# A change to a kernel

A Trainium2 kernel in Tile. Each change is traced through the code before it is run; then its result is given, and at the end why.

## The inputs

From the reference program:

~~~python
kernel_name = 'mk_flamingo_gated_d2_seqx_r4_4506b8'
~~~

The reference program's inputs, by name, type and shape:

~~~text
x: float32 [8, 512, 256]
ctx_512: float32 [8, 512, 128]
g_xattn: float32 [2]
g_ffn: float32 [2]
L0_xattn_Wk: float32 [256, 256]
L0_xattn_bk: float32 [256]
L0_xattn_Wq: float32 [256, 256]
L0_xattn_bq: float32 [256]
L0_xattn_Wv: float32 [256, 256]
L0_xattn_bv: float32 [256]
L0_xattn_Wck: float32 [128, 256]
L0_xattn_bck: float32 [256]
L0_xattn_Wcq: float32 [256, 256]
L0_xattn_bcq: float32 [256]
L0_xattn_Wcv: float32 [128, 256]
L0_xattn_bcv: float32 [256]
L0_xattn_Wp: float32 [256, 256]
L0_xattn_bp: float32 [256]
L0_ffn_W1: float32 [1024, 256]
L0_ffn_b1: float32 [1024]
L0_ffn_W2: float32 [256, 1024]
L0_ffn_b2: float32 [256]
L1_xattn_ln1_g: float32 [256]
L1_xattn_ln1_b: float32 [256]
L1_xattn_ln2_g: float32 [256]
L1_xattn_ln2_b: float32 [256]
L1_xattn_a1_wq: float32 [16, 256, 32]
L1_xattn_a1_wk: float32 [16, 256, 32]
L1_xattn_a1_wv: float32 [16, 256, 32]
L1_xattn_a1_li1_w: float32 [512, 256]
L1_xattn_a1_li1_b: float32 [256]
L1_xattn_a1_lnx_g: float32 [256]
L1_xattn_a1_lnx_b: float32 [256]
L1_xattn_a1_lny_g: float32 [256]
L1_xattn_a1_lny_b: float32 [256]
L1_xattn_a1_ln3_g: float32 [256]
L1_xattn_a1_ln3_b: float32 [256]
L1_xattn_a1_li2_w: float32 [256, 1024]
L1_xattn_a1_li2_b: float32 [1024]
L1_xattn_a1_li3_w: float32 [1024, 256]
L1_xattn_a1_li3_b: float32 [256]
L1_xattn_a2_wq: float32 [16, 256, 32]
L1_xattn_a2_wk: float32 [16, 128, 32]
L1_xattn_a2_wv: float32 [16, 128, 32]
L1_xattn_a2_li1_w: float32 [512, 256]
L1_xattn_a2_li1_b: float32 [256]
L1_xattn_a2_lnx_g: float32 [256]
L1_xattn_a2_lnx_b: float32 [256]
L1_xattn_a2_lny_g: float32 [128]
L1_xattn_a2_lny_b: float32 [128]
L1_xattn_a2_ln3_g: float32 [256]
L1_xattn_a2_ln3_b: float32 [256]
L1_xattn_a2_li2_w: float32 [256, 1024]
L1_xattn_a2_li2_b: float32 [1024]
L1_xattn_a2_li3_w: float32 [1024, 256]
L1_xattn_a2_li3_b: float32 [256]
L1_ffn_w1: float32 [1024, 256]
L1_ffn_conv_w: float32 [1024, 1, 3]
L1_ffn_conv_b: float32 [1024]
L1_ffn_w2: float32 [256, 1024]
~~~

## The kernel

This version passes the check below. Parts that the changes do not touch are left out, as marked.

~~~python
from contextlib import ExitStack
import concourse.bass as bass
import concourse.tile as tile
from concourse import mybir, bass_isa
from concourse.masks import make_identity
from concourse._compat import with_exitstack
F32 = mybir.dt.float32
BF16 = mybir.dt.bfloat16
AF = mybir.ActivationFunctionType
ALU = mybir.AluOpType
AX = mybir.AxisListType
PSUM = bass.MemoryType.PSUM
P = 128
B, T, C, CC = 8, 512, 256, 128
H = 16
NT = T // P
NB = B * NT
FF = 1024
NF = FF // P
# ... lines 20 to 25 stand in the diff
    ("a1_ln3_g", 2), ("a1_ln3_b", 2), ("a1_li2_b", 8),
    ("a2_lnx_g", 2), ("a2_lnx_b", 2), ("a2_lny_g", 1), ("a2_lny_b", 1),
    ("a2_ln3_g", 2), ("a2_ln3_b", 2), ("a2_li2_b", 8),
    ("conv_w", 24), ("conv_b", 8),
]
_ROWS_0 = ["bv", "bcv", "bp", "b2"]
_ROWS_1 = ["ln1_g", "ln1_b", "ln2_g", "ln2_b", "a1_li1_b", "a1_li3_b", "a2_li1_b", "a2_li3_b"]
_W_0 = [("wck", 512), ("wk", 1024), ("wcv", 256), ("wv", 512), ("wq", 1024), ("wcq", 1024), ("wp", 512)]
_W_A1 = [("wv", 1024), ("wq", 1024), ("wk", 1024), ("li1", 1024), ("li2", 2048), ("li3", 2048)]
_W_A2 = [("wk", 512), ("wv", 512), ("wq", 1024), ("li1", 1024), ("li2", 2048), ("li3", 2048)]
def _places(spec):
    at, out = 0, {}
    for name, n in spec:
        out[name] = (at, at + n)
        at += n
    return out, at
# ... lines 42 to 53 stand in the diff
        nc.scalar.dma_start(self.cols, ins["cols"])
        self.gate = keep.tile([P, 4], F32, name="gate")
        nc.scalar.dma_start(self.gate, ins["gates"].partition_broadcast(P))
        nc.scalar.activation(self.gate, self.gate, AF.Tanh)
        self.rows0 = keep.tile([P, len(_ROWS_0), C], F32, name="rows0")
        nc.scalar.dma_start(self.rows0, ins["rows0"].partition_broadcast(P))
        self.ident = keep.tile([P, P], F32, name="ident")
        make_identity(nc, self.ident)
        self.cmask = keep.tile([P, P], F32, name="cmask")
        nc.gpsimd.memset(self.cmask, 0.0)
        nc.gpsimd.affine_select(
            out=self.cmask, in_=self.cmask, compare_op=ALU.is_ge, fill=NEG,
            base=0, pattern=[[-1, P]], channel_multiplier=1,
        )
        self.mhalf = keep.tile([P, NT], F32, name="mhalf")
        nc.vector.memset(self.mhalf, -0.5)
        self.magic = keep.tile([P, 1], F32, name="magic")
        nc.vector.memset(self.magic, MAGIC)
# ... lines 72 to 77 stand in the diff
    def col(self, name, i=0):
        a = self.col_at[name][0] + i
        return self.cols[:, a : a + 1]
    def row0(self, name):
        return self.rows0[:, _ROWS_0.index(name), :]
    def bank(self):
        return self.m1.tile([P, T], F32, tag="m1", name="ps1")
    def ln_stats(self, x, mv, rstd):
        nc = self.nc
        n = x.shape[1]
        st = self.small.tile([P, NT, 6], F32, tag="bnst", name="bnst")
        ve = self.small.tile([P, NT], F32, tag="ve", name="ve")
        for i in range(n):
            nc.vector.bn_stats(st[:, i, :], x[:, i, :])
            nc.vector.bn_aggr(mv[:, i, :], st[:, i, :])
        nc.gpsimd.tensor_scalar(ve[:, :n], mv[:, :, 1], EPS, None, ALU.add)
        nc.gpsimd.tensor_tensor(rstd, ve[:, :n], self.mhalf[:, :n], ALU.pow)
    def ln(self, x, out):
        mv = self.small.tile([P, NT, 2], F32, tag="mv", name="mv")
        rstd = self.small.tile([P, NT], F32, tag="rstd", name="rstd")
        self.ln_stats(x, mv, rstd)
        self.normalize(x, out, mv, rstd)
    def normalize(self, x, out, mv, rstd):
        for i in range(x.shape[1]):
            self.nc.vector.tensor_scalar(
                out[:, i, :], x[:, i, :], mv[:, i, 0:1], rstd[:, i : i + 1],
                ALU.subtract, ALU.mult,
            )
    def transposed(self, z, evacuate):
        for c in range(z.shape[2] // P):
            ps = self.bank()
# ... lines 109 to 112 left out
            evacuate(c, ps)
    def project(self, w, xT, lo, n):
        ps = self.bank()
        nch = xT.shape[1]
        for c in range(nch):
            self.nc.tensor.matmul(
                ps[:n, :], w[:, c, lo : lo + n], xT[:, c, :], start=(c == 0), stop=(c == nch - 1)
            )
        return ps
    def attend(self, QT, KT, V, D, mode):
        nc, small = self.nc, self.small
        causal, strict = mode == "causal", mode == "strict"
        ov = self.bank()[:, : NT * 4 * D].rearrange("p (q j d) -> p q j d", q=NT, j=4)
        sums = small.tile([P, NT, 4], F32, tag="sums", name="sums")
        nmax = small.tile([P, NT, 4], F32, tag="nmax", name="nmax")
        for qt in range(NT):
            nk = (qt + 1) * P if causal else T
            blocks = range(qt + 1) if causal else range(qt, NT) if strict else range(NT)
            diag = slice(qt * P, (qt + 1) * P)
            for jp in range(2):
                ps = self.st.tile([P, 2, T], F32, tag="st", name="ps_s")
# ... lines 134 to 147 left out
                for jj in range(2):
                    j = 2 * jp + jj
                    nc.scalar.activation(
                        pe[:, jj, :nk], ps[:, jj, :nk], AF.Exp,
                        bias=nmax[:, qt, j : j + 1], accum_out=sums[:, qt, j : j + 1],
                    )
                if strict:
                    nc.gpsimd.affine_select(
                        out=pe[:, :, diag], in_=pe[:, :, diag], compare_op=ALU.is_gt, fill=0.0,
                        base=0, pattern=[[0, 2], [1, P]], channel_multiplier=-1,
                    )
                for jj in range(2):
# ... lines 160 to 165 left out
                    pt = self.work.tile([P, T], F32, tag="pt", name="pt", bufs=4)
# ... lines 167 to 179 left out
    def layer0_xattn(self, w8pool):
        nc, tc, ins = self.nc, self.tc, self.ins
        with (
            tc.tile_pool(name="w0", bufs=1) as wpool,
            tc.tile_pool(name="stage0", bufs=2) as stage,
# ... lines 185 to 208 left out
                xnT = work.tile([P, 2, T], F32, tag="xnT", name="xnT")
# ... lines 210 to 229 left out
                        QT = work.tile([P, T], F32, tag="QT", name="QT", bufs=4)
                        KT = work.tile([P, T], F32, tag="KT", name="KT", bufs=4)
# ... lines 232 to 272 left out
        nc, small = self.nc, self.small
# ... lines 274 to 280 left out
        sc, rs, lo, hi = one("sc"), one("rs"), one("lo"), one("hi")
# ... lines 282 to 293 left out
        nc, small = self.nc, self.small
        n = src.shape[1]
        w = stage.tile([P, n], F32, tag="wst", name=f"{name}_f")
# ... lines 297 to 310 left out
        nc.scalar.activation(w, w, AF.Identity, scale=rs, bias=self.magic)
# ... lines 312 to 314 left out
    def layer0_ffn(self):
        nc, tc, ins, small = self.nc, self.tc, self.ins, self.small
        with tc.tile_pool(name="w1", bufs=1) as wpool, tc.tile_pool(name="work1", bufs=2) as work:
# ... lines 318 to 327 left out
            with tc.tile_pool(name="hbuf", bufs=1) as hbuf:
                hT = hbuf.tile([P, B, NF, T], F32, name="hT")
# ... lines 330 to 380 left out
    def heads(self, pre, w, xnT, ynT, vt, mode):
        nc, work = self.nc, self.work
        o = work.tile([P, NT, 2 * C], F32, tag="o", name="o", bufs=1)
        for g in range(4):
            QT = work.tile([P, T], F32, tag="QT", name="QT", bufs=2)
            KT = work.tile([P, T], F32, tag="KT", name="KT", bufs=2)
            nc.scalar.mul(QT, self.project(w["wq"], xnT, g * P, P), 32.0 ** -0.5)
            nc.vector.tensor_copy(KT, self.project(w["wk"], ynT, g * P, P))
            ov, rec = self.attend(
                QT, KT, lambda kt, j: vt[:, kt, (4 * g + j) * 32 : (4 * g + j + 1) * 32], 32, mode
            )
            nc.vector.tensor_tensor(
                o[:, :, g * P : (g + 1) * P].rearrange("p q (j d) -> p q j d", j=4),
                ov, rec, ALU.mult,
            )
        oT = work.tile([P, 4, T], F32, tag="hT", name="oT", bufs=1)
        self.transposed(o, lambda c, ps: nc.scalar.copy(oT[:, c, :], ps))
        return oT
    def new_recs(self, pool):
        pass
    def close_recs(self, layer):
        pass
    def block(self, pre, w, xres, yT_src, mode, out):
        nc, work = self.nc, self.work
        z = work.tile([P, NT, C], F32, tag="z", name="z", bufs=1)
        self.ln(xres, z)
        xnT = work.tile([P, 2, T], F32, tag="xnT", name="xnT", bufs=1)
        ynT = yT_src
        if ynT is None:
            ynT = work.tile([P, 2, T], F32, tag="ynT", name="ynT", bufs=1)
        def evacuate(c, ps):
            nc.scalar.activation(
                xnT[:, c, :], ps, AF.Identity,
                scale=self.col(f"{pre}_lnx_g", c), bias=self.col(f"{pre}_lnx_b", c),
            )
            if yT_src is None:
                nc.vector.tensor_scalar(
                    ynT[:, c, :], ps, self.col(f"{pre}_lny_g", c), self.col(f"{pre}_lny_b", c),
                    ALU.mult, ALU.add,
                )
        self.transposed(z, evacuate)
        nch = ynT.shape[1]
        vt = work.tile([P, NT, 2 * C], F32, tag="vt", name="vt", bufs=1)
        for kt in range(NT):
# ... lines 425 to 431 left out
        oT = self.heads(pre, w, xnT, ynT, vt, mode)
        xo = work.tile([P, NT, C], F32, tag="xo", name="xo", bufs=1)
        b1, b3 = self.row1v(f"{pre}_li1_b"), self.row1v(f"{pre}_li3_b")
        for qt in range(NT):
# ... lines 436 to 443 left out
        z3 = work.tile([P, NT, C], F32, tag="z", name="z3", bufs=1)
        self.ln(xo, z3)
        x3T = work.tile([P, 2, T], F32, tag="xnT", name="x3T", bufs=1)
# ... lines 447 to 453 left out
        hT = work.tile([P, NF, T], F32, tag="hT", name="hT", bufs=1)
# ... lines 455 to 457 left out
        for qt in range(NT):
# ... lines 459 to 466 left out
    def row1v(self, name):
        return self.rows1[:, _ROWS_1.index(name), :]
# ... lines 469 to 471 left out
        shape = [P, NT, C]
# ... lines 473 to 477 left out
        nc, tc, ins = self.nc, self.tc, self.ins
        with tc.tile_pool(name="w2", bufs=1) as wpool, tc.tile_pool(name="work2", bufs=1) as work:
# ... lines 480 to 492 left out
            self.rows1 = wpool.tile([P, len(_ROWS_1), C], F32, name="rows1")
# ... lines 494 to 496 left out
                ctx = work.tile([P, NT, CC], F32, tag="ctx", name="ctx", bufs=1)
# ... lines 498 to 523 left out
        nc, small = self.nc, self.small
        n = src.shape[1]
        w = stage.tile([P, n], F32, tag="wst", name=f"{name}_f")
        nc.sync.dma_start(w, src)
        m = small.tile([P, 1], F32, tag="wm", name="wm")
        nc.vector.tensor_reduce(m, w, AX.X, ALU.add, apply_absolute_value=True)
# ... lines 530 to 544 left out
        ps = self.bank()
# ... lines 546 to 551 left out
    def layer1_ffn(self):
        nc, tc, ins, small = self.nc, self.tc, self.ins, self.small
        with tc.tile_pool(name="wt", bufs=1) as wpool, tc.tile_pool(name="work3", bufs=2) as work:
            with tc.tile_pool(name="stage3", bufs=2) as stage:
                w1, u1 = self.weights_ternary(wpool, stage, ins["f1_w1"], "t1")
                w2, u2 = self.weights_ternary(wpool, stage, ins["f1_w2"], "t2")
            w1 = w1.rearrange("p (c f) -> p c f", c=2)
            w2 = w2.rearrange("p (f c) -> p f c", f=NF)
# ... lines 560 to 564 left out
            for b in range(B):
                xb = self.x[:, b * NT : (b + 1) * NT, :]
# ... lines 567 to 587 left out
                for f in range(NF):
                    hp = hps[(b * NF + f) % len(hps)]
                    ps = self.project(w1, xq, f * P, P)
                    nc.vector.tensor_tensor(hp[:, 1 : T + 1], ps, ur, ALU.mult)
                    a = work.tile([P, T], F32, tag="a", name="a")
                    nc.scalar.activation(
                        a, hp[:, 0:T], AF.Identity,
                        scale=self.col("conv_w", 3 * f), bias=self.col("conv_b", f),
                    )
                    for k in (1, 2):
                        nc.vector.scalar_tensor_tensor(
                            a, hp[:, k : k + T], self.col("conv_w", 3 * f + k), a,
                            ALU.mult, ALU.add,
# ... lines 601 to 606 left out
                ps = self.bank()
# ... lines 608 to 611 left out
                m = small.tile([P, NT], F32, tag="am", name="am2")
                sc = small.tile([P, NT], F32, tag="asc", name="asc2")
                un = small.tile([P, NT], F32, tag="aun", name="aun2")
# ... lines 615 to 617 left out
                nc.scalar.copy(sr, self.as_row(sc))
                nc.vector.tensor_tensor(
                    h, h, sr.unsqueeze(1).to_broadcast([P, NF, T]), ALU.mult
                )
                hq = work.tile([P, NF, T], BF16, tag="hq", name="hq")
                nc.vector.tensor_scalar(hq, h, MAGIC, MAGIC, ALU.add, ALU.subtract)
                k = small.tile([P, NT], F32, tag="ak", name="ak")
                nc.vector.tensor_scalar(k, un, u2, self.gate[:, 3:4], ALU.mult, ALU.mult)
                for i in range(NT):
                    ps = self.bank()
                    for f in range(NF):
                        nc.tensor.matmul(
                            ps[:, :C], hq[:, f, i * P : (i + 1) * P], w2[:, f, :],
                            start=(f == 0), stop=(f == NF - 1),
                        )
                    o = work.tile([P, C], F32, tag="o", name="o", bufs=3)
                    nc.vector.scalar_tensor_tensor(
                        o, ps[:, :C], k[:, i : i + 1], xb[:, i, :], ALU.mult, ALU.add
# ... lines 636 to 648 stand in the diff
        self.recs = pool.tile([P, B * 8, 16], F32, name="recs")
        self.n_recs = 0
    def next_rec(self):
        r = self.recs[:, self.n_recs, :]
        self.n_recs += 1
        return r
    def close_recs(self, layer):
        nc, e = self.nc, self.ext[:, 2 * layer : 2 * layer + 2]
        assert self.n_recs == B * 8
        nc.vector.tensor_reduce(e[:, 0:1], self.recs, AX.XY, ALU.max)
        nc.vector.tensor_reduce(e[:, 1:2], self.recs, AX.XY, ALU.min, negate=True)
    def flag(self, pool):
        nc = self.nc
        a = pool.tile([P, 4], F32, name="fl_a")
        nc.gpsimd.partition_all_reduce(a, self.ext, P, bass_isa.ReduceOp.max)
        m = pool.tile([P, 2], F32, name="fl_m")
        nc.vector.tensor_tensor(m, a[:, 0:2], a[:, 2:4], ALU.max)
        bad = pool.tile([P, 2], F32, name="fl_b")
        nc.vector.tensor_scalar(bad[:, 0:1], m[:, 0:1], 1e30, None, ALU.is_gt)
# ... lines 668 to 723 stand in the diff
                inst.ins, self.last_pe.ins.name,
                mybir.DependencyInfo(mybir.DependencyClass.NoSync, mybir.DependencyReason.DATA),
                reason="woven order",
            )
        self.last_pe = inst
    def mm(self, out, lhsT, rhs, start=True, stop=True):
        self.pe(self.nc.tensor.matmul(out, lhsT, rhs, start=start, stop=stop, skip_group_check=True))
    def tp(self, out, in_):
        self.pe(self.nc.tensor.transpose(out, in_, self.ident))
    def proj(self, w, xT, lo):
        ps = self.bank()
        nch = xT.shape[1]
# ... lines 736 to 754 stand in the diff
            tc.tile_pool(name="w0", bufs=1) as wpool,
            tc.tile_pool(name="work0", bufs=2) as work,
            tc.tile_pool(name="stage0", bufs=1) as stage,
            tc.tile_pool(name="st0", bufs=3, space=PSUM) as self.st,
            tc.tile_pool(name="ov0", bufs=1, space=PSUM) as self.ovp,
            tc.tile_pool(name="m0", bufs=1, space=PSUM) as self.m1,
        ):
            self.work, self.stage, self.w8pool = work, stage, w8pool
            self.new_recs(wpool)
            self.load0(wpool)
            self.pending = self.last_pe = None
            self.seqs = {}
            self.norm0(0)
            for _ in self.pre0(0):
                pass
            for _ in self.pairs0(0, 0):
                pass
# ... lines 772 to 778 stand in the diff
    def dense0_a(self, b):
        if b + 1 < B:
            self.norm0(b + 1)
        yield from self.pairs0(b, 1)
        if b:
            yield from self.post0(b - 1)
        if b == 1:
            self.w8 = {
                n: self.weights8(self.w8pool, self.stage, self.ins[f"f0_{n}"], n)
                for n in ("w1", "w2")
            }
    def dense0_b(self, b):
        if b + 1 < B:
            yield from self.pre0(b + 1)
            yield from self.pairs0(b + 1, 0)
    def load0(self, wpool):
        nc, ins = self.nc, self.ins
        at, n = _places(_W_0)
        for b in range(1, B):
            nc.gpsimd.dma_start(
                self.x[:, b * NT : (b + 1) * NT, :], ins["x"][b].rearrange("(t p) c -> p t c", p=P)
            )
        self.wqk = {}
        for name in ("wck", "wcq", "wk", "wq"):
            a, e = at[name]
            nch = (e - a) // 512
            raw = self.stage.tile([P, nch, 2, 2, 4, 32], F32, tag="raw", name=f"{name}_raw", bufs=2)
            nc.sync.dma_start(raw.rearrange("p c u e j d -> p (c u e j d)"), ins["w0"][:, a:e])
            w = wpool.tile([P, nch, 2, 4, 2, 16], F32, name=f"{name}_p")
            for c in range(nch):
# ... lines 809 to 812 left out
        for name, nch in (("wcv", 1), ("wv", 2)):
            a, e = at[name]
            w = wpool.tile([P, nch, C], F32, name=f"{name}_t")
            nc.sync.dma_start(w.rearrange("p c f -> p (c f)"), ins["w0"][:, a:e])
            self.wv0[name] = w
        self.qkb = wpool.tile([P, 4, 2], F32, name="qkb")
        a = self.col_at["bq"][0]
        src = ins["cols"][:, a : a + 16].rearrange("p (k u e) -> p k u e", k=4, u=2)
# ... lines 821 to 831 left out
        pt = wpool.tile([P, 32], F32, name="par_t")
# ... lines 833 to 850 left out
        self.vts = [
            [wpool.tile([P, NT, H, 32], F32, name=f"v{s}_{i}") for i in range(2)] for s in range(2)
# ... lines 853 to 855 left out
    def norm0(self, b):
        nc, work = self.nc, self.work
        xb = self.x[:, b * NT : (b + 1) * NT, :]
# ... lines 859 to 865 left out
        self.seqs[b] = dict(ctxT=ctxT, z=z)
    def pre0(self, b):
        nc, work = self.nc, self.work
        q = self.seqs[b]
        ctxT, z = q["ctxT"], q["z"]
        xnT = q["xnT"] = work.tile([P, 2, T], F32, tag="xnT", name="xnT")
        def values(s, src, w, bias):
            vt = self.vts[s][b % 2]
            nch = src.shape[1]
            for k2 in range(NT // 2):
                ps = self.bank()
                for k in range(2):
                    kt = 2 * k2 + k
# ... lines 879 to 898 left out
    def pairs0(self, b, u):
        nc, work = self.nc, self.work
        q = self.seqs[b]
        for s in range(2):
            src = (q["xnT"], q["ctxT"])[s]
            ps = self.proj(self.wqk[("wq", "wcq")[s]], q["xnT"], u * P)
            QT = work.tile([P, T], F32, tag="QT", name="QT", bufs=4)
# ... lines 906 to 910 left out
            KT = [work.tile([P, T], F32, tag="KT", name="KT", bufs=8) for _ in range(2)]
# ... lines 912 to 918 left out
    def steps0(self, b, u):
        nc, work = self.nc, self.work
        q = self.seqs[b]
        st = {}
        def front(e, s, kt):
            QT, KT = q[u, s]
            lo = kt * P if s == 0 else 0
            pss = [self.st.tile([P, 2, T], F32, tag="st", name="ps_s") for _ in range(2)]
            for j in (2, 3, 0, 1):
                r = slice(32 * j, 32 * j + 32)
                self.mm(pss[j // 2][:, j % 2, lo:], KT[e][r, kt * P : (kt + 1) * P], QT[r, lo:])
            pt = work.tile([P, 4, T], F32, tag="pt", name="pt", bufs=3)
            for jp in range(2):
                nc.scalar.activation(pt[:, 2 * jp : 2 * jp + 2, lo:], pss[jp][:, :, lo:], AF.Exp)
            if s == 0:
                diag = pt[:, :, kt * P : (kt + 1) * P]
                nc.gpsimd.affine_select(
                    out=diag, in_=diag, compare_op=ALU.is_ge, fill=0.0,
                    base=0, pattern=[[0, 4], [1, P]], channel_multiplier=-1,
                )
            return lambda: back(e, s, kt, lo, pt)
        def back(e, s, kt, lo, pt):
            g = 2 * u + e
            if kt == 0:
                st["ov"] = self.ovp.tile([P, T], F32, tag="ov", name="ov")
            ov = st["ov"]
            vt = self.vts[s][b % 2]
            for j in (2, 3, 0, 1):
                self.mm(
                    ov[32 * j : 32 * j + 32, lo:], vt[:, kt, 4 * g + j, :], pt[:, j, lo:],
                    kt == 0, kt == NT - 1,
                )
            if kt < NT - 1:
                return
            ot = work.tile([P, 16, 32], F32, tag="ot", name="ot", bufs=2)
            nc.vector.transpose(ot.rearrange("p b d -> p (b d)"), ov)
            rec = self.next_rec()
            nc.vector.reciprocal(rec, ot[:, :, 16])
            recb = rec.unsqueeze(2).to_broadcast([P, 16, 16])
            if e == 0 and s == 0:
                st["yn"] = work.tile([P, 16, 32], F32, tag="yn", name="yn", bufs=2)
            yn = st["yn"][:, :, 16 * e : 16 * e + 16]
            if s == 0:
                nc.vector.tensor_tensor(yn, ot[:, :, 0:16], recb, ALU.mult)
            else:
                yc = work.tile([P, 16, 16], F32, tag="yc", name="yc", bufs=2)
                nc.vector.tensor_tensor(yc, ot[:, :, 0:16], recb, ALU.mult)
                nc.vector.tensor_tensor(yn, yn, yc, ALU.add)
                if e == 1:
                    yT = work.tile([P, T], F32, tag="yT", name="yT", bufs=4)
                    nc.vector.transpose(yT, st["yn"].rearrange("p b d -> p (b d)"))
                    q["yT", u] = yT
        return [
            lambda e=e, s=s, kt=kt: front(e, s, kt)
            for e in range(2) for s in range(2) for kt in range(NT)
        ]
    def post0(self, b):
        nc = self.nc
        q = self.seqs.pop(b)
        xb = self.x[:, b * NT : (b + 1) * NT, :]
        for q2 in range(NT // 2):
            ps = self.bank()
            for k in range(2):
                qt = 2 * q2 + k
                for u in range(2):
                    self.mm(
                        ps[:, k * C : (k + 1) * C], q["yT", u][:, qt * P : (qt + 1) * P],
                        self.wp[:, u, :], u == 0, u == 1,
                    )
            x2 = xb[:, 2 * q2 : 2 * q2 + 2, :]
            nc.vector.scalar_tensor_tensor(
                x2, ps.rearrange("p (k c) -> p k c", k=2), self.gate[:, 0:1], x2, ALU.mult, ALU.add
            )
            yield 1.7
        sl = slice(b * NT, (b + 1) * NT)
        self.ln_stats(xb, self.mv1[:, sl, :], self.rstd1[:, sl])
        for k, op in ((0, ALU.max), (1, ALU.min)):
            e = self.ext1[:, k, sl]
            nc.vector.tensor_reduce(e, xb, AX.X, op)
            nc.vector.tensor_tensor(e, e, self.mv1[:, sl, 0], ALU.subtract)
            nc.vector.tensor_tensor(e, e, self.rstd1[:, sl], ALU.mult)
# ... lines 1000 to 1037 stand in the diff
    if isinstance(k, Fast):
        k.flag(ctx.enter_context(tc.tile_pool(name="flags", bufs=1)))
    k.layer1_ffn()
@with_exitstack
def flamingo_kernel(ctx: ExitStack, tc: tile.TileContext, ins, out):
    nc = tc.nc
    pool = ctx.enter_context(tc.tile_pool(name="flag", bufs=1))
    fast = Fast(tc, ins, out)
    fast.flag_i = pool.tile([1, 1], mybir.dt.int32, name="flag_i")
    run(tc, fast)
    bad = nc.values_load(fast.flag_i[0:1, 0:1])
    with tc.If(bad > 0):
        run(tc, General(tc, ins, out))
def _pack(v):
# ... lines 1052 to 1054 left out
    def chunks(w):
        n = w.shape[0] // P
        return w.reshape(n, P, -1).transpose(1, 0, 2).reshape(P, -1)
    def heads32(w):
        out = np.zeros((*w.shape[:-1], H, 32), f32)
        out[..., :16] = w.reshape(*w.shape[:-1], H, 16)
        return out.reshape(*w.shape[:-1], H * 32)
# ... lines 1062 to 1067 left out
    cols = {
# ... lines 1069 to 1072 left out
    for pre in ("a1", "a2"):
        for n in ("lnx_g", "lnx_b", "lny_g", "lny_b", "ln3_g", "ln3_b", "li2_b"):
            cols[f"{pre}_{n}"] = l1(f"{pre}_{n}")
    packed = []
    for name, n in _COLS:
        if name == "conv_w":
            c = a["L1_ffn_conv_w"].reshape(NF, P, 3).transpose(1, 0, 2).reshape(P, 3 * NF)
        else:
            c = colsof(cols[name])
        assert c.shape == (P, n), (name, c.shape)
# ... lines 1083 to 1110 left out
def kernel(**inputs):
# ... lines 1112 to 1117 left out
    arrays, ins = {}, {}
    for name, a in _pack(inputs).items():
        a = _np.ascontiguousarray(a)
        arrays[f"in_{name}_dram"] = a
        ins[name] = nc.dram_tensor(
# ... lines 1123 to 1129 left out
~~~

## The check

Each version is built for the chip and then run in the instruction-level simulator with its race detector on. The run must end, and the outputs must be finite and agree with the reference within bounds. A version can fail by a data race, a semaphore race, a deadlock, NaN or inf, wrong values, a read of memory that it has not written, or a refusal by the build. The simulator fills memory that was never written with NaN and refuses most reads of bytes that still belong to an earlier tile. Tile gives a tile its slot at its first write; tiles of one tag take their slots in the order in which the code first writes them, while other ready work may be reordered; a deadlock over slots is found when the kernel is built.

## Change 1, to the kernel above

~~~diff
--- before.py
+++ after.py
@@ -20,6 +20,7 @@
 EPS = 1e-5
 MAGIC = 12582912.0
 NEG = -1.0e30
+WAIT = 4.0
 _COLS = [
     ("bq", 4), ("bk", 4), ("bcq", 4), ("bck", 4), ("b1", 8),
     ("a1_lnx_g", 2), ("a1_lnx_b", 2), ("a1_lny_g", 2), ("a1_lny_b", 2),
@@ -42,12 +43,12 @@
 class General:
     def __init__(self, tc, ins, out):
         self.tc, self.nc, self.ins, self.out = tc, tc.nc, ins, out
-    def setup(self, ctx):
+    def setup(self, ctx, ctx0):
         nc, tc, ins = self.nc, self.tc, self.ins
         keep = ctx.enter_context(tc.tile_pool(name="keep", bufs=1))
         self.small = ctx.enter_context(tc.tile_pool(name="small", bufs=3))
         self.open_psum(ctx)
-        self.x = keep.tile([P, NB, C], F32, name="x")
+        self.x = self.home_of_x(keep, ctx, ctx0).tile([P, NB, C], F32, name="x")
         nc.sync.dma_start(self.x[:, 0:NT, :], ins["x"][0].rearrange("(t p) c -> p t c", p=P))
         self.col_at, ncol = _places(_COLS)
         self.cols = keep.tile([P, ncol], F32, name="cols")
@@ -72,6 +73,8 @@
         self.mv1 = keep.tile([P, NB, 2], F32, name="mv1")
         self.rstd1 = keep.tile([P, NB], F32, name="rstd1")
         self.ext1 = keep.tile([P, 2, NB], F32, name="ext1")
+    def home_of_x(self, keep, ctx, ctx0):
+        return keep
     def open_psum(self, ctx):
         self.st = ctx.enter_context(self.tc.tile_pool(name="st", bufs=2, space=PSUM))
         self.m1 = ctx.enter_context(self.tc.tile_pool(name="m1", bufs=4, space=PSUM))
@@ -636,13 +639,19 @@
                     )
                     nc.sync.dma_start(self.out[b, i * P : (i + 1) * P, :], o)
 class Fast(General):
-    def setup(self, ctx):
-        super().setup(ctx)
+    def setup(self, ctx, ctx0):
+        super().setup(ctx, ctx0)
         nc, tc = self.nc, self.tc
-        keep = ctx.enter_context(tc.tile_pool(name="keep2", bufs=1))
+        keep = self.keep2
+        dram = ctx.enter_context(tc.tile_pool(name="dram", bufs=1, space=bass.MemoryType.DRAM))
+        self.xd = [dram.tile([P, NT, C], F32, name=f"xd{b}") for b in range(B)]
+        self.xd2 = [dram.tile([P, NT, C], F32, name=f"xd2_{b}") for b in range(B)]
         self.ones = keep.tile([P, 32], F32, name="ones")
         nc.vector.memset(self.ones, 1.0)
         self.ext = keep.tile([P, 4], F32, name="ext")
+    def home_of_x(self, keep, ctx, ctx0):
+        self.keep2 = ctx.enter_context(self.tc.tile_pool(name="keep2", bufs=1))
+        return ctx0.enter_context(self.tc.tile_pool(name="x", bufs=1))
     def open_psum(self, ctx):
         pass
     def new_recs(self, pool):
@@ -668,56 +677,6 @@
         nc.vector.tensor_scalar(bad[:, 1:2], m[:, 1:2], -1e-30, None, ALU.is_gt)
         nc.vector.tensor_tensor(bad[:, 0:1], bad[:, 0:1], bad[:, 1:2], ALU.max)
         nc.vector.tensor_copy(self.flag_i, bad[0:1, 0:1])
-    def attend(self, QT, KT, V, mode, sums_apart):
-        nc, work = self.nc, self.work
-        causal, strict = mode == "causal", mode == "strict"
-        ov = self.bank()
-        sm = self.bank() if sums_apart else None
-        order = list(reversed(range(NT))) if strict else list(range(NT))
-        for n, kt in enumerate(order):
-            lo = kt * P if causal else 0
-            diag = slice(kt * P, (kt + 1) * P)
-            pt = work.tile([P, 4, T], F32, tag="pt", name="pt", bufs=3)
-            pss = []
-            for jp in range(2):
-                ps = self.st.tile([P, 2, T], F32, tag="st", name="ps_s")
-                pss.append(ps)
-                for jj in range(2):
-                    r = slice(32 * (2 * jp + jj), 32 * (2 * jp + jj) + 32)
-                    nc.tensor.matmul(ps[:, jj, lo:], KT[r, diag], QT[r, lo:], start=True, stop=True)
-            for jp in range(2):
-                nc.scalar.activation(pt[:, 2 * jp : 2 * jp + 2, lo:], pss[jp][:, :, lo:], AF.Exp)
-            if causal:
-                nc.gpsimd.affine_select(
-                    out=pt[:, :, diag], in_=pt[:, :, diag], compare_op=ALU.is_ge, fill=0.0,
-                    base=0, pattern=[[0, 4], [1, P]], channel_multiplier=-1,
-                )
-                parts = [(lambda j: pt[:, j, lo:], slice(lo, T))]
-            elif strict:
-                dg = work.tile([P, 4, P], F32, tag="dg", name="dg", bufs=2)
-                nc.gpsimd.affine_select(
-                    out=dg, in_=pt[:, :, diag], compare_op=ALU.is_gt, fill=0.0,
-                    base=0, pattern=[[0, 4], [-1, P]], channel_multiplier=1,
-                )
-                parts = [(lambda j: dg[:, j, :], diag)]
-                if kt:
-                    parts.insert(0, (lambda j: pt[:, j, : kt * P], slice(0, kt * P)))
-            else:
-                parts = [(lambda j: pt[:, j, :], slice(0, T))]
-            if sums_apart:
-                for j in range(4):
-                    nc.tensor.matmul(
-                        sm[32 * j : 32 * j + 32, :], self.ones, pt[:, j, :],
-                        start=(n == 0), stop=(n == NT - 1), skip_group_check=True,
-                    )
-            for i, (rhs, cols) in enumerate(parts):
-                for j in range(4):
-                    nc.tensor.matmul(
-                        ov[32 * j : 32 * j + 32, cols], V(kt, j), rhs(j),
-                        start=(n == 0 and i == 0),
-                        stop=(n == NT - 1 and i == len(parts) - 1), skip_group_check=True,
-                    )
-        return ov, sm
     def pe(self, inst):
         if self.last_pe is not None:
             self.tc.add_manual_dep(
@@ -736,19 +695,24 @@
         for c in range(nch):
             self.mm(ps, w[:, c, lo : lo + P], xT[:, c, :], c == 0, c == nch - 1)
         return ps
-    def weave(self, fronts, dense, total):
+    def weave(self, fronts, dense, total, rest_first=False):
         done = 0.0
         for i, front in enumerate(fronts):
             back = front()
+            if rest_first and self.pending is not None:
+                self.flush()
             for cost in dense:
-                done += cost
-                if done >= total * (i + 1) / (len(fronts) - 2):
+                done += WAIT if cost is None else cost
+                if cost is None or done >= total * (i + 1) / (len(fronts) - 2):
                     break
             if self.pending is not None:
-                self.pending()
+                self.flush()
             self.pending = back
         for _ in dense:
             pass
+    def flush(self):
+        self.pending()
+        self.pending = None
     def layer0_xattn(self, w8pool):
         nc, tc = self.nc, self.tc
         with (
@@ -772,7 +736,7 @@
             for b in range(B):
                 self.weave(self.steps0(b, 0), self.dense0_a(b), 15.0)
                 self.weave(self.steps0(b, 1), self.dense0_b(b), 19.0)
-            self.pending()
+            self.flush()
             for _ in self.post0(B - 1):
                 pass
             self.close_recs(0)
@@ -1000,38 +964,346 @@
     def layer0_ffn(self):
         with self.tc.tile_pool(name="m1f", bufs=8, space=PSUM) as self.m1:
             super().layer0_ffn()
+        for b in range(B):
+            self.nc.sync.dma_start(
+                self.xd[b].rearrange("p t c -> p (t c)"),
+                self.x[:, b * NT : (b + 1) * NT, :].rearrange("p t c -> p (t c)"),
+            )
     def layer1_xattn(self):
+        nc, tc = self.nc, self.tc
         with (
-            self.tc.tile_pool(name="st1", bufs=2, space=PSUM) as self.st,
-            self.tc.tile_pool(name="m1a", bufs=4, space=PSUM) as self.m1,
+            tc.tile_pool(name="w2", bufs=1) as wpool,
+            tc.tile_pool(name="wst", bufs=1) as self.wst,
+            tc.tile_pool(name="work2", bufs=1) as work,
+            tc.tile_pool(name="st1", bufs=2, space=PSUM) as self.st,
+            tc.tile_pool(name="ac1", bufs=1, space=PSUM) as self.ovp,
+            tc.tile_pool(name="m1a", bufs=2, space=PSUM) as self.m1,
         ):
-            super().layer1_xattn()
-    def layer1_ffn(self):
-        with self.tc.tile_pool(name="m1g", bufs=8, space=PSUM) as self.m1:
-            super().layer1_ffn()
-    def heads(self, pre, w, xnT, ynT, vt, mode):
-        nc, work = self.nc, self.work
-        oT = work.tile([P, 4, T], F32, tag="hT", name="oT", bufs=1)
-        for g in range(4):
-            QT = work.tile([P, T], F32, tag="QT", name="QT", bufs=2)
-            KT = work.tile([P, T], F32, tag="KT", name="KT", bufs=2)
-            nc.scalar.mul(QT, self.project(w["wq"], xnT, g * P, P), 32.0 ** -0.5)
-            nc.vector.tensor_copy(KT, self.project(w["wk"], ynT, g * P, P))
-            ov, sm = self.attend(
-                QT, KT, lambda kt, j: vt[:, kt, (4 * g + j) * 32 : (4 * g + j + 1) * 32], mode, True
+            self.work = work
+            self.new_recs(wpool)
+            self.last_pe = self.pending = None
+            self.seqs = {b: {} for b in range(B)}
+            self.load1(wpool)
+            for _ in self.pre1(0):
+                pass
+            for p in range(B // 2):
+                b, c = 2 * p, 2 * p + 1
+                if p:
+                    self.slot1(b, 0, self.both(self.mlp1(c - 2, 1), self.pre1(c)), 82.0)
+                else:
+                    self.slot1(b, 0, self.pre1(c), 22.0)
+                self.slot1(c, 0, self.mlp1(b, 0), 72.0)
+                self.slot1(b, 1, self.mlp1(c, 0), 72.0)
+                if c + 1 < B:
+                    self.slot1(c, 1, self.both(self.mlp1(b, 1), self.pre1(c + 1)), 82.0)
+                else:
+                    self.slot1(c, 1, self.mlp1(b, 1), 54.0)
+            self.flush()
+            for _ in self.mlp1(B - 1, 1):
+                pass
+            self.close_recs(1)
+    def slot1(self, b, blk, dense, total):
+        self.weave(self.steps1(b, blk), dense, total, rest_first=True)
+    def both(self, one, two):
+        live = [[one, 0], [two, 0]]
+        while live:
+            for s in list(live):
+                if s[1] and len(live) > 1:
+                    s[1] -= 1
+                    continue
+                try:
+                    cost = next(s[0])
+                except StopIteration:
+                    live.remove(s)
+                    continue
+                if cost is None and len(live) > 1:
+                    s[1] = 2
+                else:
+                    yield cost
+    def load1(self, wpool):
+        nc, ins = self.nc, self.ins
+        self.rows1 = wpool.tile([P, len(_ROWS_1), C], F32, name="rows1")
+        nc.scalar.dma_start(self.rows1, ins["rows1"].partition_broadcast(P))
+        self.w1s = []
+        for pre, spec, nchy in (("a1", _W_A1, 2), ("a2", _W_A2, 1)):
+            at, _ = _places(spec)
+            w = {}
+            for name, nch, ln in (("wq", 2, "lnx"), ("wk", nchy, "lny"), ("wv", nchy, "lny")):
+                a, e = at[name]
+                t = w[name] = wpool.tile([P, nch, 2 * C], F32, name=f"{pre}_{name}")
+                nc.sync.dma_start(t.rearrange("p c f -> p (c f)"), ins[f"w_{pre}"][:, a:e])
+                ps = self.bank()
+                if name == "wv":
+                    for c in range(nch):
+                        self.mm(
+                            ps, self.col(f"{pre}_{ln}_b", c).to_broadcast([P, P]), t[:, c, :],
+                            c == 0, c == nch - 1,
+                        )
+                    bias = wpool.tile([P, 2 * C], F32, name=f"{pre}_{name}_b")
+                    nc.vector.tensor_copy(bias, ps)
+                else:
+                    for g in range(4):
+                        for c in range(nch):
+                            self.mm(
+                                ps[:, g : g + 1], t[:, c, g * P : (g + 1) * P],
+                                self.col(f"{pre}_{ln}_b", c), c == 0, c == nch - 1,
+                            )
+                    bias = wpool.tile([P, 4], F32, name=f"{pre}_{name}_b")
+                    s = 32.0 ** -0.5 if name == "wq" else 1.0
+                    nc.vector.tensor_scalar(bias, ps[:, 0:4], s, None, ALU.mult)
+                w[name + "_b"] = bias
+                for c in range(nch):
+                    nc.vector.tensor_scalar(
+                        t[:, c, :], t[:, c, :], self.col(f"{pre}_{ln}_g", c), None, ALU.mult
+                    )
+            self.w1s.append(w)
+        self.wl = {}
+        for name in ("li1", "li2", "li3"):
+            self.next_weight(name, 0)
+    def next_weight(self, name, blk):
+        spec, pre = ((_W_A1, "a1"), (_W_A2, "a2"))[blk]
+        a, e = _places(spec)[0][name]
+        nch = {"li1": 4, "li2": 2, "li3": NF}[name]
+        t = self.wst.tile([P, nch, (e - a) // nch], F32, tag=name, name=name)
+        self.nc.sync.dma_start(t.rearrange("p c f -> p (c f)"), self.ins[f"w_{pre}"][:, a:e])
+        self.wl[name] = t
+    def after(self, name, b, blk):
+        if (b, blk) == (B - 1, 1):
+            return
+        nxt = (1 - blk if b % 2 else blk)
+        self.next_weight(name, nxt)
+    def transpose1(self, z, evacuate):
+        for c in range(z.shape[2] // P):
+            ps = self.bank()
+            for i in range(NT):
+                self.tp(ps[:, i * P : (i + 1) * P], z[:, i, c * P : (c + 1) * P])
+            evacuate(c, ps)
+            yield 0.9
+    def values1(self, b, blk, src):
+        nc = self.nc
+        w = self.w1s[blk]
+        vt = self.seqs[b]["vt"] = self.work.tile([P, NT, 2 * C], F32, tag="vt", name="vt", bufs=2)
+        nch = src.shape[1]
+        for kt in range(NT):
+            ps = self.bank()
+            for c in range(nch):
+                self.mm(ps, src[:, c, kt * P : (kt + 1) * P], w["wv"][:, c, :], c == 0, c == nch - 1)
+            nc.vector.tensor_tensor(vt[:, kt, :], ps, w["wv_b"], ALU.add)
+            yield 1.0 * nch
+    def pair1(self, b, blk, g):
+        nc, work, q, w = self.nc, self.work, self.seqs[b], self.w1s[blk]
+        ps = self.proj(w["wq"], q["zT"], g * P)
+        QT = work.tile([P, T], F32, tag="QT", name="QT", bufs=2)
+        nc.scalar.activation(
+            QT, ps, AF.Identity, scale=32.0 ** -0.5, bias=w["wq_b"][:, g : g + 1]
+        )
+        yield 2.0
+        src = q["cT"] if blk else q["zT"]
+        ps = self.proj(w["wk"], src, g * P)
+        KT = work.tile([P, T], F32, tag="KT", name="KT", bufs=2)
+        nc.vector.tensor_scalar(KT, ps, w["wk_b"][:, g : g + 1], None, ALU.add)
+        q["QK", g] = (QT, KT)
+        yield 1.0 * src.shape[1]
+    def pre1(self, b):
+        nc, work, q, small = self.nc, self.work, self.seqs[b], self.small
+        xb = work.tile([P, NT, C], F32, tag="xb", name="xb", bufs=2)
+        nc.sync.dma_start(
+            xb.rearrange("p t c -> p (t c)"), self.xd[b].rearrange("p t c -> p (t c)")
+        )
+        mv = small.tile([P, NT, 2], F32, tag="mv", name="mv")
+        rstd = small.tile([P, NT], F32, tag="rstd", name="rstd")
+        st = small.tile([P, NT, 6], F32, tag="bnst", name="bnst")
+        for i in range(NT):
+            nc.vector.bn_stats(st[:, i, :], xb[:, i, :])
+            nc.vector.bn_aggr(mv[:, i, :], st[:, i, :])
+        nc.gpsimd.tensor_scalar(rstd, mv[:, :, 1], 1.0 + EPS, EPS * EPS, ALU.mult, ALU.add)
+        nc.gpsimd.tensor_tensor(rstd, rstd, self.mhalf, ALU.pow)
+        res3 = q["res3"] = work.tile([P, NT, C], F32, tag="res3", name="res3", bufs=2)
+        self.normalize(xb, res3, mv, rstd)
+        yield from self.enter1(b, 0, "ln1", "a1")
+        yield from self.values1(b, 0, q["zT"])
+        yield from self.pair1(b, 0, 0)
+    def enter1(self, b, blk, ln, pre):
+        nc, work, q = self.nc, self.work, self.seqs[b]
+        res3 = q["res3"]
+        shape = [P, NT, C]
+        def row(name):
+            return self.row1v(name).unsqueeze(1).to_broadcast(shape)
+        nc.vector.tensor_tensor(res3, res3, row(f"{ln}_g"), ALU.mult)
+        nc.gpsimd.tensor_tensor(res3, res3, row(f"{ln}_b"), ALU.add)
+        z = work.tile(shape, F32, tag="z", name="z", bufs=2)
+        self.ln(res3, z)
+        res1 = q["res1"] = work.tile(shape, F32, tag="res1", name="res1", bufs=2)
+        nc.gpsimd.tensor_tensor(res1, res3, row(f"{pre}_li1_b"), ALU.add)
+        nc.gpsimd.tensor_tensor(res3, res3, row(f"{pre}_li3_b"), ALU.add)
+        yield None
+        yield None
+        zT = q["zT"] = work.tile([P, 2, T], F32, tag="zT", name="zT", bufs=2)
+        yield from self.transpose1(z, lambda c, ps: nc.scalar.copy(zT[:, c, :], ps))
+    def keys1(self, b):
+        nc, work, q = self.nc, self.work, self.seqs[b]
+        ctx = work.tile([P, NT, CC], F32, tag="ctx", name="ctx")
+        nc.gpsimd.dma_start(ctx, self.ins["ctx"][b].rearrange("(t p) c -> p t c", p=P))
+        self.ln(ctx, ctx)
+        yield None
+        cT = q["cT"] = work.tile([P, 1, T], F32, tag="cT", name="cT", bufs=2)
+        yield from self.transpose1(ctx, lambda c, ps: nc.scalar.copy(cT[:, c, :], ps))
+        yield from self.values1(b, 1, cT)
+    def mlp1(self, b, blk):
+        nc, work, q = self.nc, self.work, self.seqs[b]
+        pre = ("a1", "a2")[blk]
+        res1, res3 = q["res1"], q["res3"]
+        li1, li2, li3 = (self.wl[n] for n in ("li1", "li2", "li3"))
+        xo = work.tile([P, NT, C], F32, tag="xo", name="xo")
+        yield None
+        for q2 in range(NT // 2):
+            ps = self.bank()
+            for k in range(2):
+                qt = 2 * q2 + k
+                for g in range(4):
+                    self.mm(
+                        ps[:, k * C : (k + 1) * C], q["oT", g][:, qt * P : (qt + 1) * P],
+                        li1[:, g, :], g == 0, g == 3,
+                    )
+                if k:
+                    s = slice(2 * q2, 2 * q2 + 2)
+                    nc.vector.tensor_tensor(
+                        xo[:, s, :], ps.rearrange("p (k c) -> p k c", k=2), res1[:, s, :], ALU.add
+                    )
+                yield 2.0
+        self.after("li1", b, blk)
+        z = work.tile([P, NT, C], F32, tag="z", name="z3", bufs=2)
+        self.ln(xo, z)
+        nc.gpsimd.tensor_tensor(res3, res3, xo, ALU.add)
+        if blk:
+            xb = work.tile([P, NT, C], F32, tag="xb", name="xr", bufs=2)
+            nc.sync.dma_start(
+                xb.rearrange("p t c -> p (t c)"), self.xd[b].rearrange("p t c -> p (t c)")
             )
+            nc.vector.scalar_tensor_tensor(
+                res3, res3, self.gate[:, 1:2], xb, ALU.mult, ALU.add
+            )
+            yield None
+        else:
+            yield from self.keys1(b)
+        x3T = work.tile([P, 2, T], F32, tag="x3T", name="x3T")
+        yield from self.transpose1(
+            z,
+            lambda c, ps: nc.scalar.activation(
+                x3T[:, c, :], ps, AF.Identity,
+                scale=self.col(f"{pre}_ln3_g", c), bias=self.col(f"{pre}_ln3_b", c),
+            ),
+        )
+        hT = work.tile([P, NF, T], F32, tag="hT", name="hT")
+        for f in range(NF):
+            ps = self.proj(li2, x3T, f * P)
+            nc.scalar.activation(hT[:, f, :], ps, AF.Identity, bias=self.col(f"{pre}_li2_b", f))
+            yield 2.0
+        self.after("li2", b, blk)
+        nc.scalar.activation(hT, hT, AF.Gelu)
+        yield None
+        for q2 in range(NT // 2):
+            ps = self.bank()
+            for k in range(2):
+                qt = 2 * q2 + k
+                for f in range(NF):
+                    self.mm(
+                        ps[:, k * C : (k + 1) * C], hT[:, f, qt * P : (qt + 1) * P], li3[:, f, :],
+                        f == 0, f == NF - 1,
+                    )
+                if k:
+                    p2 = ps.rearrange("p (k c) -> p k c", k=2)
+                    r = res3[:, 2 * q2 : 2 * q2 + 2, :]
+                    if blk:
+                        nc.vector.scalar_tensor_tensor(
+                            r, p2, self.gate[:, 1:2], r, ALU.mult, ALU.add
+                        )
+                    else:
+                        nc.vector.tensor_tensor(r, p2, r, ALU.add)
+                yield 4.0
+        self.after("li3", b, blk)
+        if blk:
+            nc.sync.dma_start(
+                self.xd2[b].rearrange("p t c -> p (t c)"), res3.rearrange("p t c -> p (t c)")
+            )
+            del self.seqs[b]
+            return
+        self.ln(res3, res3)
+        yield from self.enter1(b, 1, "ln2", "a2")
+        yield from self.pair1(b, 1, 0)
+    def steps1(self, b, blk):
+        nc, work, q = self.nc, self.work, self.seqs[b]
+        strict = blk == 0
+        order = list(reversed(range(NT))) if strict else list(range(NT))
+        st = {}
+        def front(g, n):
+            kt = order[n]
+            if n == 0:
+                st["next"] = self.pair1(b, blk, g + 1) if g < 3 else iter(())
+            QT, KT = q["QK", g]
+            diag = slice(kt * P, (kt + 1) * P)
+            pss = [self.st.tile([P, 2, T], F32, tag="st", name="ps_s") for _ in range(2)]
+            for j in (2, 3, 0, 1):
+                r = slice(32 * j, 32 * j + 32)
+                self.mm(pss[j // 2][:, j % 2, :], KT[r, diag], QT[r, :])
+            pt = work.tile([P, 4, T], F32, tag="pt", name="pt", bufs=3)
+            for jp in range(2):
+                nc.scalar.activation(pt[:, 2 * jp : 2 * jp + 2, :], pss[jp], AF.Exp)
+            parts = [(pt, slice(0, T))]
+            if strict:
+                dg = work.tile([P, 4, P], F32, tag="dg", name="dg", bufs=2)
+                nc.gpsimd.affine_select(
+                    out=dg, in_=pt[:, :, diag], compare_op=ALU.is_gt, fill=0.0,
+                    base=0, pattern=[[0, 4], [-1, P]], channel_multiplier=1,
+                )
+                parts = [(pt, slice(0, kt * P))] if kt else []
+                parts.append((dg, diag))
+            if n in (1, 2):
+                next(st["next"], None)
+            return lambda: back(g, n, kt, pt, parts)
+        def back(g, n, kt, pt, parts):
+            if n == 0:
+                st["sm"] = self.ovp.tile([P, T], F32, tag="sm", name="sm")
+                st["ov"] = self.ovp.tile([P, T], F32, tag="ov", name="ov")
+            sm, ov = st["sm"], st["ov"]
+            for j in (2, 3, 0, 1):
+                self.mm(sm[32 * j : 32 * j + 32, :], self.ones, pt[:, j, :], n == 0, n == NT - 1)
+            for i, (p, cols) in enumerate(parts):
+                for j in (2, 3, 0, 1):
+                    h = 4 * g + j
+                    self.mm(
+                        ov[32 * j : 32 * j + 32, cols], q["vt"][:, kt, 32 * h : 32 * h + 32],
+                        p[:, j, : cols.stop - cols.start],
+                        n == 0 and i == 0, n == NT - 1 and i == len(parts) - 1,
+                    )
+            if n < NT - 1:
+                return
             rec = self.next_rec()
             rt = work.tile([P, 16, 32], F32, tag="rt", name="rt", bufs=1)
             nc.vector.transpose(rt.rearrange("p b d -> p (b d)"), sm)
             nc.vector.reciprocal(rec, rt[:, :, 0])
             rb = work.tile([P, T], F32, tag="rb", name="rb", bufs=2)
             nc.vector.transpose(rb, rec.unsqueeze(2).to_broadcast([P, 16, 32]))
-            nc.vector.tensor_tensor(oT[:, g, :], ov, rb, ALU.mult)
-        return oT
+            oT = q["oT", g] = work.tile([P, T], F32, tag="oT", name="oT", bufs=6)
+            nc.vector.tensor_tensor(oT, ov, rb, ALU.mult)
+        return [lambda g=g, n=n: front(g, n) for g in range(4) for n in range(NT)]
+    def layer1_ffn(self):
+        with (
+            self.tc.tile_pool(name="m1g", bufs=8, space=PSUM) as self.m1,
+            self.tc.tile_pool(name="xf", bufs=1) as pool,
+        ):
+            self.x = pool.tile([P, NB, C], F32, name="xf")
+            for b in range(B):
+                self.nc.gpsimd.dma_start(
+                    self.x[:, b * NT : (b + 1) * NT, :].rearrange("p t c -> p (t c)"),
+                    self.xd2[b].rearrange("p t c -> p (t c)"),
+                )
+            super().layer1_ffn()
 @with_exitstack
 def run(ctx: ExitStack, tc: tile.TileContext, k):
-    k.setup(ctx)
-    with tc.tile_pool(name="w8", bufs=1) as w8pool:
+    with ExitStack() as ctx0:
+        k.setup(ctx, ctx0)
+        w8pool = ctx0.enter_context(tc.tile_pool(name="w8", bufs=1))
         k.layer0_xattn(w8pool)
         k.layer0_ffn()
     k.layer1_xattn()
~~~

### Trace

1. The diff, in order.
 - `WAIT` is added. `setup` takes `ctx0`, and `home_of_x` puts Fast's `x` (32 KiB per partition) in a pool closed after layer 0.
 - Fast gains DRAM tiles `xd`/`xd2`.
 - Fast's `attend` and `heads` are removed.
 - `weave` gains `rest_first` and None costs, and `flush` clears `pending`.
 - `layer0_ffn` spills `x` to `xd`.
 - Layer 1 is rewritten as woven generators over PSUM pools `st1` (2), `ac1` (tags `sm`, `ov`) and `m1a` (2), and work tags `QT`/`KT` (bufs=2), `oT` (6), `pt` (3), `z`, `vt`, `hT` and others.
 - `layer1_ffn` reloads `x` from `xd2`. `run` closes `ctx0` before layer 1.

2. Pool order. `keep`, `small` and `keep2` open on `ctx`, then `x` on `ctx0`, then the DRAM pool on `ctx`, then `w8` on `ctx0`. Closing `ctx0` drops `w8` and `x`, the last two SBUF pools; the DRAM pool lies in another memory. General keeps `x` in `keep`. This nests properly.

3. SBUF space in layer 1, bytes per partition.
 - `w2`: recs 4096, rows1 8192, a1 weights 12288, its biases 2048+64, a2 weights 8192, its biases 2048+64, so 36992.
 - `wst`: 4096+8192+8192 = 20480.
 - `work2`: vt 16384, QT and KT 8192, xb/res3/z/res1/zT 5×8192 = 40960, ctx 2048, cT 4096, xo 4096, x3T 4096, hT 16384, pt 24576, dg 4096, rt 2048, rb 4096, oT 12288, so 143360.
 - These make 200832. The printed `keep`, `keep2` and flag tiles come to about 6430, and `small` to roughly 2000.
 - About 209.3 thousand stands against about 212,800 usable (the Trainium skill's SBUF page puts about 208 KiB past the descriptor scratch). It appears to fit, though `small` has omitted tags.

4. PSUM space. `st1` has two tiles of 4 KiB, so four banks; `sm` and `ov` take two; `m1a` takes two. That is eight of eight, so every projection and MLP tile rotates through two banks.

5. Flags in shared banks. In `load1` each column group `g` finishes before the next start clears the bank's bits. In `mlp1` the `k=0` half ends before `k=1` starts. In `back`, the strict order begins with kt=3: part 0 covers columns 0:384 with start, and `dg` covers 384:512 without start, so it overwrites where the bits are clear. Later trips accumulate on the same columns. The PSUM page's rule on `first_mm` is met.

6. Weights and counts. `mlp1` runs (b,0), (c,0), (b,1), (c,1); `after` gives next blocks 0, 1, 1, 0, which match. `next_rec` runs 4×2×8 = 64 times, equal to `B * 8`. `rest_first` flushes g=3's `back` before `mlp1` reads `q["oT", 3]`.

7. Can `QT`/`KT` with bufs=2 hold everything alive? `steps1` makes group g+1 at fronts n=1 (QT) and n=2 (KT), so at i=4g+1 and 4g+2. Dense work also makes group 0 of a coming slot, call it N, by `pair1`, under the same tags. N stays live until that slot's front 3. When N arrives is therefore decisive.

8. Slot (1,0) with `mlp1(0,0)`, total 72. Costs: 4+8+4+0.9+4+1.8+16+4+16+8+1.8+3 = 71.5. N comes at the very end, near i=13, with g=3 live and g=2 finished. Two slots suffice.

9. Slot (0,0) with `pre1(1)`, total 22. Two Nones take i=0 and 1, then each front takes one item: QT N at i=8, KT N at i=9. QT of g=3 (front 9) must await g=2's last read at front 11, holding one bank; KT of g=3 holds the second from front 10. No dense matmul remains after i=9, so front 11 goes through and frees them. Closed, but it shows that held banks matter.

10. Slot (1,1), the first with `both(mlp1(0,1), pre1(2))`, total 82; threshold 5.857·(i+1). `both` swallows Nones while two are live: `s[1] = 2` and no yield.
 - i=0: three li1 items, done 6.
 - i=1: li1 #4, two transposes and v0 of pre1, done 11.8 against 11.71.
 - i=2: v1, t0, v2, t1, done 17.6 against 17.57.
 - i=3: v3, f0, and pre1's QT N, done 23.6 against 23.43.
 - i=4: f1, KT N, f2, done 29.6 against 29.29.
 - i=5: f3, f4, f5, done 35.6 against 35.14.
 - i=6: f6, f7, then the Gelu None breaks.

 So N is made at i=3 and 4, with most of `mlp1` still to come.

11. Follow the slots in that trip. QT writes in code order: g0, g1 (front 1), N (after front 3), g2 (front 5). N takes g0's slot, since g0 was last read by front 3. At front 5, g1 is needed through front 7 and N into the next weave. QT of g2 therefore cannot be written before front 7's score matmuls, and its projection keeps one `m1a` bank. f3, f4 and f5 use the other in turn: their `hT` activations are independent and may pass the stuck one. At front 6 the KT projection of g2 takes the second bank; its KT write also waits for front 7, because KT slots hold g1 and N.

12. Can anything free a bank before front 7? Dense i=6 issues f6 through `self.proj(li2, x3T, f * P)`, which needs an `m1a` bank, and both are held. Could PE run front 7 ahead of f6? `mm` calls `self.pe`, which adds a dependency on `last_pe` with reason "woven order", and f6 precedes front 7. So f6 waits for a bank, the bank for the QT or KT evacuation, that for a work slot, that for front 7, and front 7 for f6. The cycle closes. Same-tag first writes keep code order, so g2 cannot overtake N. Even picking any free bank rather than rotating gives no escape.

13. Other places, briefly. `pt` with three and `dg` with two cover front i and back i-1. `oT` with six: g=2 of the next block needs readers issued in the first dense steps. DRAM tiles are each written once before being read. None of these is met earlier.

14. Forecast: the build should find a slot deadlock in slot (1,1), because two QT/KT slots and two projection banks cannot carry an early-made group beside a running MLP under the fixed PE order. The tight SBUF sum is a lesser risk and appears to fit.

Verdict before the run: it deadlocks (chance of passing: 8 in 100).

### Result

The version deadlocked.

~~~text
DeadlockException: Deadlock detected!
Tile ctx_9997 (needed by I-9998, InstDMACopy from kernel.py::1146) is waiting for a slot of tag 'ctx' (without tag= or offset=, a tile's tag is its name) of pool 'work2' (bufs=1); all of that tag's slots are held by ctx_9360.
Tile li2_8375 (needed by I-8376, InstDMACopy from kernel.py::1068) is waiting for a slot of tag 'li2' (without tag= or offset=, a tile's tag is its name) of pool 'wst' (bufs=1); all of that tag's slots are held by li2_7776.
Tile li3_8500 (needed by I-8501, InstDMACopy from kernel.py::1068) is waiting for a slot of tag 'li3' (without tag= or offset=, a tile's tag is its name) of pool 'wst' (bufs=1); all of that tag's slots are held by li3_7901.
Tile res3_8084 (needed by I-8085, InstTensorScalarPtr from kernel.py::105) is waiting for a slot of tag 'res3' (without tag= or offset=, a tile's tag is its name) of pool 'work2' (bufs=2); all of that tag's slots are held by res3_6267, res3_6362.
Tile li1_8725 (needed by I-8726, InstDMACopy from kernel.py::1068) is waiting for a slot of tag 'li1' (without tag= or offset=, a tile's tag is its name) of pool 'wst' (bufs=1); all of that tag's slots are held by li1_8164.
Tile xr_8747 (needed by I-8748, InstDMACopy from kernel.py::1180) is waiting for a slot of tag 'xb' of pool 'work2' (bufs=2); all of that tag's slots are held by xb_8069, xb_8624.
If the tiles on a line above must be live at the same time, raise bufs= for their tag or give some of them another tag.
  line 1398, in kernel: with _tile.TileContext(nc) as tc:
~~~

## Trying a fix

The deciding line is `res3_8084`, the tile `pre1(2)` writes in `normalize`; `res3_6267` and `res3_6362` belong to sequences 0 and 1. In slot (1,1), `both` swallows the first None of `mlp1(0,1)`, so `pre1(2)` starts at once. Sequence 0 keeps its `res3` until its `xd2` store, after all li2 and li3 matmuls. The woven order puts the transposes of `pre1(2)` before most of those, closing a cycle. `li2_8375` and `li3_8500` wait behind it; `xr_8747` meets the same overlap in slot (2,0). Steps 10 to 12 show that early start also overfilling QT/KT. A repair must finish one sequence before the next enters. Running `both` in sequence mends both calls; a third `res3` (4096 bytes) likely overruns step 3's total.

~~~diff
--- before.py
+++ after.py
@@ -1006,19 +1006,6 @@
         self.weave(self.steps1(b, blk), dense, total, rest_first=True)
     def both(self, one, two):
-        live = [[one, 0], [two, 0]]
-        while live:
-            for s in list(live):
-                if s[1] and len(live) > 1:
-                    s[1] -= 1
-                    continue
-                try:
-                    cost = next(s[0])
-                except StopIteration:
-                    live.remove(s)
-                    continue
-                if cost is None and len(live) > 1:
-                    s[1] = 2
-                else:
-                    yield cost
+        yield from one
+        yield from two
     def load1(self, wpool):
         nc, ins = self.nc, self.ins
~~~

The old `res3` is stored before `pre1` asks for its slot, so two suffice. Recounted against 82.0, `mlp1` ends at i=8, and QT and KT of the coming group arrive at i=12, after front 11 has read group 2; two slots and two banks carry that. `res1`, `xb`, `zT`, `vt` and `oT` also keep within their counts. No space is added. Left-out lines and a later fault in layer 1 or its reload remain the risk. Chance of passing: 83 in 100.

The patched version passed the check.

The pass confirms that running `both` in sequence removes the slot cycle; it was not run on a chip. It cures the fault but gives up `pre1` filling the waits of `mlp1(b, 1)`. "before most of those" should be all: step 10 puts the transposes ahead of f0. "A repair must finish one sequence before the next enters" is too strong: another `res3` slot, with room found for it, would also break this cycle, though not the `QT`/`KT` cycle of steps 11 and 12.

## Why change 1 failed

Rule, from the code and the message: a slot must not wait on work that a fixed order puts behind its own consumer. Before the change, the printed layer 1 matmuls, such as those of `project`, carried no "woven order"; `pe` adds it, and two `res3` slots cannot carry a third sequence begun before the first has ended.

On a chip. The build stops while the instructions are being ordered, so no program exists and nothing reaches a chip.

The trace in hindsight. The forecast of a deadlock in slot (1,1) was right, but not by the reported cause: the run bears out `res3`, not `QT`/`KT`. Step 10 found the deciding slot and recounts correctly, yet no step asked how many `res3` are live there.

Step 13's "None of these is met earlier" holds for the tiles it names, but its list leaves out `res3`, which is asked for at i=0 and stops the fixed matmul order at i=1, ahead of fronts 5 to 7. Step 14's "because two QT/KT slots" is therefore false as the reported cause.

The cycle of steps 11 and 12 follows from the code, but no run showed it alone. The patched version still has two `QT` and two `KT`, and lacks that cycle because the coming group arrives at i=12. Step 3's fit was left partly open by omitted `small` tags; the patched version adds no space and builds.

To carry over. When generators of several sequences are woven under a fixed matmul order, count for every tag how many of its tiles are live at once, and check that the release of the oldest does not stand behind a matmul that needs the newest, directly or through a held bank.
